# A change to a kernel

A Trainium2 kernel in Tile for eight cores. Each change is traced through the code before it is run; then its result is given, and at the end why.

## The inputs

From the reference program:

~~~python
kernel_name = 'mk_sandwich_d1_jaxref_r4_1a8b54'
~~~

The reference program's inputs, by name, type and shape, before any split over the cores:

~~~text
L0_attn_x: bfloat16 [16, 1024, 256]
L0_attn_w_in: bfloat16 [256, 1024]
L0_attn_conv_w: bfloat16 [512, 1, 4]
L0_attn_conv_b: bfloat16 [512]
L0_attn_w_xproj: bfloat16 [512, 32]
L0_attn_w_dt: bfloat16 [512, 512]
L0_attn_b_dt: bfloat16 [512]
L0_attn_A_log: bfloat16 [512, 16]
L0_attn_D: bfloat16 [512]
L0_attn_w_out: bfloat16 [512, 256]
L0_attn_ln_g: bfloat16 [256]
L0_attn_ln_b: bfloat16 [256]
L0_ffn_Win: bfloat16 [256, 64]
L0_ffn_bin_: bfloat16 [64]
L0_ffn_W1: bfloat16 [64, 16]
L0_ffn_b1: bfloat16 [64, 16]
L0_ffn_W2: bfloat16 [64, 16]
L0_ffn_b2: bfloat16 [64]
L0_ffn_Wout: bfloat16 [64, 256]
L0_ffn_bout: bfloat16 [256]
~~~

## The kernel

This version passes the check below. Lines that stand in the diff are not repeated here, as marked.

~~~python
import contextlib
from concourse import bass, mybir
from concourse.kernels.custom_comms.mesh import tile_mesh_allgather_device
F32 = mybir.dt.float32
BF = mybir.dt.bfloat16
AF = mybir.ActivationFunctionType
OP = mybir.AluOpType
GROUPS = [list(range(8))]
P = 128
L = 1024
# ... lines 11 to 17 stand in the diff
def kernel(tc, ins, outs):
    nc = tc.nc
    V, S, G, T = nc.vector, nc.scalar, nc.gpsimd, nc.tensor
    x = ins["L0_attn_x"]
    out = outs[0]
    with contextlib.ExitStack() as es:
        es.enter_context(nc.allow_non_contiguous_dma(reason="small vectors"))
        es.enter_context(nc.allow_low_precision(reason="bf16 operands"))
        const = es.enter_context(tc.tile_pool(name="const", bufs=1))
        sb = es.enter_context(tc.tile_pool(name="sb", bufs=1))
        psum = es.enter_context(tc.tile_pool(name="psum", bufs=1, space=bass.MemoryType.PSUM))
        dram = es.enter_context(tc.tile_pool(name="dram", bufs=1, space=bass.MemoryType.DRAM))
        ET = mybir.EngineType
# ... lines 31 to 37 stand in the diff
        w_out = const.tile([P, 4, 256], BF, name="w_out")
        Win = const.tile([P, 2, 64], BF, name="Win")
        Wo2 = const.tile([65, 256], BF, name="Wo2")
        W1s = const.tile([64, 16], BF, name="W1s")
# ... lines 42 to 57 stand in the diff
        G.affine_select(
            out=ident[:, :], in_=ident[:, :], pattern=[[1, P]], compare_op=OP.is_equal,
            fill=0.0, base=0, channel_multiplier=-1,
        )
        G.dma_start(cbb[:, 0:4], ins["L0_attn_conv_b"].rearrange("(j p) -> p j", p=P))
        G.dma_start(cbb[:, 4:8], ins["L0_attn_b_dt"].rearrange("(j p) -> p j", p=P))
        nc.sync.dma_start(w_xp[:, :, :], ins["L0_attn_w_xproj"].rearrange("(k p) n -> p k n", p=P))
        nc.sync.dma_start(w_dt[:, :, :], ins["L0_attn_w_dt"].rearrange("(k p) n -> p k n", p=P))
        nc.sync.dma_start(
            Ab[:, :].rearrange("p (j n) -> p j n", n=16), ins["L0_attn_A_log"].rearrange("(j p) n -> p j n", p=P)
# ... lines 68 to 74 stand in the diff
        nc.sync.dma_start(Win[:, :, :], ins["L0_ffn_Win"].rearrange("(k p) n -> p k n", p=P))
        nc.sync.dma_start(Wo2[0:64, :], ins["L0_ffn_Wout"][:, :])
        nc.sync.dma_start(Wo2[64:65, :], ins["L0_ffn_bout"][:].unsqueeze(0))
        nc.sync.dma_start(W1s[:, :], ins["L0_ffn_W1"][:, :])
# ... lines 79 to 88 stand in the diff
        fvf = const.tile([64, 2], F32, name="fvf")
        w2f = const.tile([P, 8], F32, name="w2f")
# ... lines 91 to 97 stand in the diff
                G.memset(sTg[k][64:65, :], 1.0)
                G.memset(gTg[k][64:65, :], 1.0)
            G.affine_select(
                out=W1sel[0:64, :, :], in_=W1s[:, :].unsqueeze(1).to_broadcast([64, 64, 16]),
                pattern=[[1, 64], [0, 16]], compare_op=OP.is_equal, fill=0.0, base=0, channel_multiplier=-1,
            )
        def build_ffn_consts2():
            G.affine_select(
                out=W2sel[:, :, :], in_=w2f[:, :].unsqueeze(2).to_broadcast([P, 8, 64]),
                pattern=[[128, 8], [-16, 64]], compare_op=OP.is_ge, fill=0.0, base=0, channel_multiplier=1,
            )
            G.affine_select(
                out=W2sel[:, :, :], in_=W2sel[:, :, :],
                pattern=[[-128, 8], [16, 64]], compare_op=OP.is_ge, fill=0.0, base=15, channel_multiplier=-1,
# ... lines 112 to 131 stand in the diff
            V.bn_stats(t6[:, :], src)
            V.bn_aggr(dst, t6[:, :])
        def x_stats(b, k0, k1):
            for k in range(k0, k1):
                stats1(st[b]["mv"][:, k, :], x_sb[b][:, k, :])
        def x_r2(b, k0, k1):
            s = st[b]
            rstd(s["r2"][:, k0:k1], s["mv"][:, k0:k1, 1], EPS * EPS / (1.0 + EPS))
            neg_mr(s["nm2"][:, k0:k1], s["mv"][:, k0:k1, 0], s["r2"][:, k0:k1])
        def x_r1(b):
# ... lines 142 to 147 stand in the diff
            if eng is S:
                S.copy(o, i)
            else:
                eng.tensor_copy(o, i)
        def pre_xn(b, h, eng):
            s = st[b]
            s["xn", h] = []
            for k in range(4):
                kk = h * 4 + k
                if k % 2 == 0:
                    xp = sb.tile([P, 2, 256], BF, tag="xn1", bufs=2, name="xn")
                xn = xp[:, k % 2, :]
                eng.tensor_scalar(
                    xn, x_sb[b][:, kk, :], s["r2"][:, kk : kk + 1], s["nm2"][:, kk : kk + 1],
# ... lines 162 to 223 stand in the diff
                    T.matmul(
# ... lines 225 to 255 stand in the diff
            s["u", j, h] = u
# ... lines 257 to 272 stand in the diff
            for key, col, nb in (("dB", n, 17), ("dC", 16 + n, len(MSET) + 1)):
                if key == "dC" and n not in MSET:
                    continue
                if h0 == 0:
                    s[key, n] = sb.tile([P, NB, P], BF, tag=key, bufs=nb, name=key)
                G.affine_select(
                    out=s[key, n][:, k0:k1, :],
                    in_=s["BT"][:, k0:k1, col].unsqueeze(2).to_broadcast([P, k1 - k0, P]),
                    pattern=[[0, k1 - k0], [1, P]], compare_op=OP.is_equal, fill=0.0, base=0, channel_multiplier=-1,
                )
        units = []
        first = {}
        for b in range(2):
            for j in range(4):
                cuts = {(0, 0): (0, 512, 1024), (1, 3): (0, 512, 768, 1024)}.get((b, j), (0, L))
                for t0, t1 in zip(cuts, cuts[1:]):
                    first[b, j, t0] = len(units)
                    units += [(b, j, n, t0, t1) for n in range(16)]
        NU = len(units)
        live = {}
        def width(i):
            return units[i][4] - units[i][3]
        def m_load_c(i):
            b, j, n, t0, t1 = units[i]
            w = t1 - t0
            per = min(2, L // w)
            if n not in DSET or DSET.index(n) % per:
                return
            grp = DSET[DSET.index(n) : DSET.index(n) + per]
            step = grp[1] - grp[0] if len(grp) > 1 else 1
            cb = sb.tile([P, L], BF, tag="cb", bufs=3, name="cb")
            cv = cb[:, 0 : len(grp) * w].rearrange("p (g w) -> p g w", w=w)
            src = st[b]["Cd"][grp[0] : grp[-1] + 1 : step, t0:t1]
            nc.sync.dma_start(cv, src.unsqueeze(0).to_broadcast([P, len(grp), w]))
            for k, m in enumerate(grp):
                live["cb", i + m - n] = cb[:, k * w : k * w + w]
        def m_exp(i):
            b, j, n, t0, t1 = units[i]
            w = t1 - t0
            per = L // w
            if n % per == 0:
                live["at"] = sb.tile([P, L], F32, tag="a", bufs=5, name="a")
            k = n % per
            a = live["at"][:, k * w : k * w + w]
            S.activation(a, st[b]["dt", j][:, t0:t1], AF.Exp, scale=A[:, j * 16 + n : j * 16 + n + 1])
            live["a", i] = a
# ... lines 319 to 325 stand in the diff
                    bp[:, k * P : k * P + P], s["uT", j][:, kk, :], s["dB", n][:, kk, :], start=True, stop=True
                )
            live["b", i] = bp
            assert ("uTd", b, j, (t1 - 1) // H) in live, (i, units[i])
# ... lines 330 to 336 stand in the diff
                V.tensor_copy(hlast[:, b, n : n + 1], h[:, t1 - t0 - 1 : t1 - t0])
            live["h", i] = h
        def m_ch(i):
            b, j, n, t0, t1 = units[i]
# ... lines 341 to 357 stand in the diff
            b, j, n, t0, t1 = units[i]
            s = st[b]
            if n == 0:
                if t0 == 0:
                    s["yg", j] = sb.tile([P, L], BF, tag="yg", bufs=6, name="yg")
                for c0 in range(t0, t1, H):
                    live["y", c0] = ps([P, min(H, t1 - c0)], F32, tag="y1" if c0 == H else "y0", name="y")
            hT, hc = live.pop(("hT", i), None), live.pop(("hc", i), None)
            for c0 in range(t0, t1, H):
                c1 = min(c0 + H, t1)
                y = live["y", c0]
                if n == 0:
                    T.matmul(y[:, :], diagD[:, j, :], s["xb", j][:, c0:c1], start=True, stop=False)
                if hc is not None:
                    T.matmul(y[:, :], ident[:, :], hc[:, c0 - t0 : c1 - t0], start=False, stop=(n == 15))
                else:
                    for k in range((c1 - c0) // P):
                        T.matmul(
                            y[:, k * P : k * P + P], hT[:, (c0 - t0) // P + k, :], s["dC", n][:, c0 // P + k, :],
                            start=False, stop=False,
                        )
        def m_gate(i):
            b, j, n, t0, t1 = units[i]
            s = st[b]
            for c0 in range(t0, t1, H):
                c1 = min(c0 + H, t1)
                V.tensor_tensor(s["yg", j][:, c0:c1], live["y", c0][:, :], s["sz", j][:, c0:c1], op=OP.mult)
        def post(b, g, tail=False, last=False):
            last = last or tail
            s = st[b]
# ... lines 388 to 433 stand in the diff
                    k = k0 + e
                    G.tensor_scalar(
                        W["xh"][:, e, :], x_sb[b][:, k, :], s["r1"][:, k : k + 1], s["nm1"][:, k : k + 1],
# ... lines 437 to 443 stand in the diff
                        T.matmul(
# ... lines 445 to 480 stand in the diff
                    )
                    hr = sb.tile([P, 256], BF, tag="hr", bufs=3, name="hr")
                    if tail and m % 2:
                        V.tensor_scalar(hr[:, :], ph, 0.0, None, op0=OP.max)
                    else:
                        S.activation(hr[:, :], ph, AF.Relu)
                    W["hr", m] = hr
# ... lines 488 to 518 stand in the diff
                    for e in range(2):
                        every = sb.tile([P, 8, 256], BF, tag="a", bufs=5, name="ev")
                        tile_mesh_allgather_device(
                            tc, every[:, :, :], W["ot"][:, e, :], "R p f -> S p R f", replica_groups=GROUPS
                        )
                        nc.sync.dma_start(ov[b, k0 + e], every[:, :, :])
                elif par:
                    W["every"] = dram.tile([P, 8, 1024], BF, tag="every", bufs=3, name="every")
                    tile_mesh_allgather_device(
                        tc, W["every"][:, :, :], s["ot"][:, :, :].rearrange("p a b -> p (a b)"), "R p f -> S p R f",
                        replica_groups=GROUPS,
# ... lines 530 to 582 stand in the diff
        for j in range(4):
            G.tensor_scalar(diagD[:, j, :], ident[:, :], Df[:, j : j + 1], 1.0, op0=OP.mult, op1=OP.mult)
        x_stats(0, 4, 8)
        x_r2(0, 4, 8)
        sched = {}
        locks = set()
        def at(step, *thunks):
            sched.setdefault(step, []).extend(thunks)
        def group(step, thunks, per, pre=None, post_=None):
            k = 0
            for q in range(0, len(thunks), per):
                at(step + k, *thunks[q : q + per])
                locks.add(step + k)
                k += 1
        def lam(f, *a):
            return lambda: f(*a)
        for n in range(2, 16):
# ... lines 600 to 613 stand in the diff
        at(20, lam(x_stats, 1, 0, 4))
        at(21, lam(x_stats, 1, 4, 8), lam(x_r2, 1, 0, 8), lam(x_r1, 0), lam(x_r1, 1))
        group(22, [lam(pre_z, 0, j, h) for j in range(4) for h in range(2)], 2)
        for j in range(1, 4):
            for h in range(2):
                s0 = 26 + 2 * h if j == 1 else 16 * j + 2 + 5 * h
                at(s0, lam(pre_u, 0, j, h, G))
# ... lines 621 to 635 stand in the diff
        group(66, [lam(pre_z, 1, j, h) for j in range(4) for h in range(2)], 3)
        for n in range(16):
            at(66 + n, lam(build_diag, 1, n))
        group(81, [lam(pre_dt, 1, j, h) for j in range(1, 4) for h in range(2)], 2)
        for j in range(4):
            for h in range(2):
                s0 = (0, 86, 100, 114)[j] + 4 * h if j else 68 + 4 * h
                if j == 1:
                    s0 += 1
                at(s0, lam(pre_u, 1, j, h, G))
                at(s0 + 1, lam(pre_uT, 1, j, h, S))
        early = {}
        def seq(thunks, s0):
            hs = 2 * s0 + 1
            for adv, t in thunks:
# ... lines 651 to 665 stand in the diff
        loaded = 0
        gates = {}
        for i in range(-1, NU + 40):
            if i not in locks or i < 0:
                while emitted < NU and cols_e + width(emitted) - cols_s <= CAP + (0 if i < 0 else 0):
                    m_exp(emitted)
                    cols_e += width(emitted)
                    emitted += 1
            while loaded < NU and loaded <= i + 5:
                m_load_c(loaded)
                loaded += 1
            for t in early.pop(i, []):
                t()
            if 0 <= i + 1 < NU:
                m_b(i + 1)
            if 0 <= i < NU:
                assert ("a", i) in live, i
                m_scan(i)
                cols_s += width(i)
            if 0 <= i - 1 < NU:
# ... lines 686 to 696 stand in the diff
~~~

## The check

Each version is built for the chip and then run in the instruction-level simulator with its race detector on. The run must end, and the outputs must be finite and agree with the reference within bounds. A version can fail by a data race, a semaphore race, a deadlock, NaN or inf, wrong values, a read of memory that it has not written, or a refusal by the build. The simulator fills memory that was never written with NaN and refuses most reads of bytes that still belong to an earlier tile. Tile gives a tile its slot at its first write; tiles of one tag take their slots in the order in which the code first writes them, while other ready work may be reordered; a deadlock over slots is found when the kernel is built.

## Change 1, to the kernel above

~~~diff
--- before.py
+++ after.py
@@ -11,7 +11,7 @@
 NB = 8
 H = 512
 EPS = 1e-5
-MSET = (0, 3, 5, 8, 10, 13)
+MSET = (0, 3, 6, 9, 12)
 DSET = tuple(n for n in range(16) if n not in MSET)
 def input_shard_spec():
     return {"L0_attn_x": (("core_a", "core_b", "hbm"), None, None)}
@@ -31,7 +31,10 @@
         es.enter_context(tc.manual_schedule(engines={ET.PE, ET.Activation, ET.DVE, ET.Pool}))
         x_sb = [const.tile([P, NB, 256], BF, name=f"x{b}") for b in range(2)]
         xr = x.rearrange("b (n p) d -> b p n d", p=P)
-        w_in = const.tile([P, 2, 1024], BF, name="w_in")
+        w_z = const.tile([P, 2, 512], BF, name="w_z")
+        W4 = const.tile([P, 4, 2, 512], BF, name="W4")
+        w_x = sb.tile([P, 2, 512], BF, tag="a", bufs=5, name="w_x")
+        cwB = sb.tile([P, 512, 4], BF, tag="a", bufs=5, name="cwB")
         w_in_r = ins["L0_attn_w_in"].rearrange("(k p) n -> p k n", p=P)
         w_xp = const.tile([P, 4, 32], BF, name="w_xp")
         w_dt = const.tile([P, 4, 512], BF, name="w_dt")
@@ -42,16 +45,17 @@
         W1sel = const.tile([65, 64, 16], BF, name="W1sel")
         W2sel = const.tile([P, 8, 64], BF, name="W2sel")
         fv = const.tile([64, 2], BF, name="fv")
-        cwb = const.tile([P, 16], BF, name="cwb")
         gbb = const.tile([P, 4], BF, name="gbb")
         cbb = const.tile([P, 8], BF, name="cbb")
         Ab = const.tile([P, 64], BF, name="Ab")
         Db = const.tile([P, 4], BF, name="Db")
         w2b = const.tile([P, 8], BF, name="w2b")
         nc.sync.dma_start(x_sb[0][:, 0:4, :], xr[0, :, 0:4, :])
-        S.dma_start(cwb[:, :].rearrange("p (j k) -> p j k", k=4), ins["L0_attn_conv_w"].rearrange("(j p) o k -> p j (o k)", p=P))
+        S.dma_start(w_x[:, :, :], w_in_r[:, :, 0:512])
+        nc.sync.dma_start(
+            cwB[:, :, :], ins["L0_attn_conv_w"].rearrange("j o k -> o j k").to_broadcast([P, 512, 4])
+        )
         S.dma_start(gbb[:, 0:2], ins["L0_attn_ln_g"].rearrange("(k p) -> p k", p=P))
-        nc.sync.dma_start(w_in[:, :, 0:512], w_in_r[:, :, 0:512])
         S.dma_start(gbb[:, 2:4], ins["L0_attn_ln_b"].rearrange("(k p) -> p k", p=P))
         ident = const.tile([P, P], BF, name="ident")
         G.memset(ident[:, :], 1.0)
@@ -68,7 +72,7 @@
         )
         nc.sync.dma_start(x_sb[0][:, 4:8, :], xr[0, :, 4:8, :])
         G.dma_start(Db[:, :], ins["L0_attn_D"].rearrange("(j p) -> p j", p=P))
-        nc.sync.dma_start(w_in[:, :, 512:1024], w_in_r[:, :, 512:1024])
+        nc.sync.dma_start(w_z[:, :, :], w_in_r[:, :, 512:1024])
         nc.sync.dma_start(x_sb[1][:, :, :], xr[1])
         G.dma_start(w2b[:, :], ins["L0_ffn_W2"].rearrange("(q m) h -> (m h) q", q=8))
         nc.sync.dma_start(w_out[:, :, :], ins["L0_attn_w_out"].rearrange("(k p) n -> p k n", p=P))
@@ -79,10 +83,8 @@
         nc.sync.dma_start(W1sel[64:65, :, :], ins["L0_ffn_b1"][:, :].unsqueeze(0))
         nc.sync.dma_start(fv[:, 0:1], ins["L0_ffn_bin_"][:].unsqueeze(1))
         nc.sync.dma_start(fv[:, 1:2], ins["L0_ffn_b2"][:].unsqueeze(1))
-        diagW = const.tile([P, 16, P], BF, name="diagW")
         diagD = const.tile([P, 4, P], BF, name="diagD")
         A = const.tile([P, 64], F32, name="A")
-        cwf = const.tile([P, 16], F32, name="cwf")
         gbf = const.tile([P, 4], F32, name="gbf")
         cbf = const.tile([P, 8], F32, name="cbf")
         Df = const.tile([P, 4], F32, name="Df")
@@ -91,7 +93,23 @@
         sTg = [const.tile([65, 256], BF, name=f"sTg{k}") for k in range(2)]
         gTg = [const.tile([65, 256], BF, name=f"gTg{k}") for k in range(2)]
         hlast = const.tile([P, 2, 16], F32, name="hlast")
+        Winc = const.tile([P, 2, 64], BF, name="Winc")
+        ones = const.tile([P, P], BF, name="ones")
+        def center_rows(w):
+            t6 = sb.tile([P, 6], F32, tag="bn6", bufs=8, name="bn6")
+            mv = sb.tile([P, 2], F32, tag="mvw", bufs=2, name="mvw")
+            n = w.shape[0]
+            V.bn_stats(t6[0:n, :], w)
+            V.bn_aggr(mv[0:n, :], t6[0:n, :])
+            V.tensor_scalar(w, w, mv[0:n, 0:1], None, op0=OP.subtract)
+        def center_win():
+            pw = bank()[:, 0:64]
+            for c in range(2):
+                T.matmul(pw, ones[:, :], Win[:, c, :], start=(c == 0), stop=(c == 1))
+            for c in range(2):
+                V.tensor_tensor(Winc[:, c, :], Win[:, c, :], pw, op=OP.subtract)
         def build_ffn_consts():
+            G.memset(ones[:, :], 1.0 / 256)
             G.tensor_copy(w2f[:, :], w2b[:, :])
             G.tensor_copy(fvf[:, :], fv[:, :])
             for k in range(2):
@@ -112,20 +130,31 @@
             )
         st = [dict() for _ in range(2)]
         misc = psum.tile([P, 512], F32, tag="misc", bufs=1, name="misc")
-        trb = misc[:, 0:256].bitcast(BF).rearrange("p (k f) -> p k f", f=P)
         held = []
-        def ps(shape, dt, tag="ps", bufs=1, name="ps"):
+        turn = [0, 0]
+        def ps(shape, dt, tag="ps", name="ps"):
             assert tag != "ps" or not held, held
             return psum.tile(shape, dt, tag=tag, bufs=2 if tag == "b" else 1, name=name)
+        def half():
+            turn[0] ^= 1
+            return misc[:, 256 * turn[0] : 256 * turn[0] + 256]
+        def bank(tag=None):
+            if tag:
+                return psum.tile([P, 512], F32, tag=tag, bufs=2 if tag == "b" else 1, name="bk")[:, :]
+            turn[1] ^= 1
+            if held or turn[1]:
+                return misc[:, :]
+            return ps([P, 512], F32)[:, :]
         for b in range(2):
             s = st[b]
             s["mv"] = const.tile([P, NB, 2], F32, name=f"mv{b}")
-            for key in ("r1", "nm1", "r2", "nm2"):
+            for key in ("r1", "nm1", "r2", "nm2", "nm"):
                 s[key] = const.tile([P, NB], F32, name=f"{key}_{b}")
         def neg_mr(o, mean, r):
-            V.scalar_tensor_tensor(o, mean, -1.0, r, op0=OP.mult, op1=OP.mult)
-        def rstd(o, var, eps):
-            G.tensor_scalar(o, var, eps, 1.0, op0=OP.add, op1=OP.mult)
+            G.tensor_tensor(o, mean, r, op=OP.mult)
+            G.tensor_scalar(o, o, -1.0, 0.0, op0=OP.mult, op1=OP.add)
+        def rstd(o, var, eps, scale=1.0):
+            G.tensor_scalar(o, var, scale, eps, op0=OP.mult, op1=OP.add)
             G.tensor_tensor(o, o, mhalf[:, 0:1].to_broadcast(list(o.shape)), op=OP.pow)
         def stats1(dst, src):
             t6 = sb.tile([P, 6], F32, tag="bn6", bufs=8, name="bn6")
@@ -142,6 +171,7 @@
             s = st[b]
             rstd(s["r1"][:, :], s["mv"][:, :, 1], EPS)
             neg_mr(s["nm1"][:, :], s["mv"][:, :, 0], s["r1"][:, :])
+            G.tensor_scalar(s["nm"][:, :], s["mv"][:, :, 0], -1.0, 0.0, op0=OP.mult, op1=OP.add)
         mhalf = const.tile([P, 1], F32, name="mhalf")
         G.memset(mhalf[:, :], -0.5)
         def copy(eng, o, i):
@@ -162,62 +192,56 @@
                     op0=OP.mult, op1=OP.add,
                 )
                 s["xn", h].append(xn)
-        def pre_xnT(b, h, eng1=S, tag="ps"):
+        def pre_xnT(b, h, eng1=S, tag=None):
             s = st[b]
             if h == 0:
-                s["xnT"] = sb.tile([P, 2, L], BF, tag="xnT", bufs=1, name="xnT")
-            pt = ps([P, 2, H], BF, tag=tag)
+                s["xnT"] = sb.tile([P, 2, 4 + L], BF, tag="xnT", bufs=1, name="xnT")
+                G.memset(s["xnT"][:, :, 0:4], 0.0)
+            pt = bank(tag).bitcast(BF).rearrange("p (c f) -> p c f", c=2)
             for c in range(2):
                 for k in range(4):
                     T.transpose(pt[:, c, k * P : k * P + P], s["xn", h][k][:, c * P : c * P + P], ident[:, :])
-                o = s["xnT"][:, c, h * H : h * H + H]
+                o = s["xnT"][:, c, 4 + h * H : 4 + h * H + H]
                 g_, b_ = gbf[:, c : c + 1], gbf[:, 2 + c : 3 + c]
                 if c == 1 and eng1 is V:
                     V.tensor_scalar(o, pt[:, c, :], g_, b_, op0=OP.mult, op1=OP.add)
                 else:
                     S.activation(o, pt[:, c, :], AF.Identity, scale=g_, bias=b_)
-        def pre_in(b, j, h, eng, tag="ps"):
+        def build_w4(j, eng):
+            for k in range(4):
+                eng.tensor_tensor(
+                    W4[:, k, :, j * P : j * P + P], w_x[:, :, j * P : j * P + P],
+                    cwB[:, j * P : j * P + P, k].unsqueeze(1).to_broadcast([P, 2, P]), op=OP.mult,
+                )
+        def pre_conv(b, j, h, tag=None):
             s = st[b]
             if h == 0:
-                t = sb.tile([P, 4 + L], BF, tag="xbraw", bufs=6, name="xbraw")
-                s["xbraw", j] = t
-                G.memset(t[:, 0:3], 0.0)
-            t = s["xbraw", j]
-            p0 = ps([P, H], F32, tag=tag)
+                s["xb", j] = sb.tile([P, L], BF, tag="xb", bufs=6, name="xb")
+            p1 = bank(tag)
+            for k in range(4):
+                for c in range(2):
+                    T.matmul(
+                        p1, W4[:, k, c, j * P : j * P + P],
+                        s["xnT"][:, c, 1 + h * H + k : 1 + h * H + k + H],
+                        start=(k + c == 0), stop=(k + c == 4),
+                    )
+            S.activation(s["xb", j][:, h * H : h * H + H], p1, AF.Silu, bias=cbf[:, j : j + 1])
+        def pre_z(b, j, h):
+            s = st[b]
+            if h == 0:
+                s["sz", j] = sb.tile([P, L], BF, tag="sz", bufs=5, name="sz")
+            p0 = bank()
             for c in range(2):
                 T.matmul(
-                    p0[:, :], w_in[:, c, j * P : j * P + P], s["xnT"][:, c, h * H : h * H + H],
+                    p0, w_z[:, c, j * P : j * P + P], s["xnT"][:, c, 4 + h * H : 4 + h * H + H],
                     start=(c == 0), stop=(c == 1),
                 )
-            copy(eng, t[:, 3 + h * H : 3 + h * H + H], p0[:, :])
-        def pre_conv(b, j, h, tag="ps"):
-            s = st[b]
-            if h == 0:
-                s["xb", j] = sb.tile([P, L], BF, tag="xb", bufs=6, name="xb")
-            t = s["xbraw", j]
-            p1 = ps([P, H], F32, tag=tag)
-            for k in range(4):
-                T.matmul(
-                    p1[:, :], diagW[:, j * 4 + k, :], t[:, h * H + k : h * H + k + H],
-                    start=(k == 0), stop=(k == 3),
-                )
-            S.activation(s["xb", j][:, h * H : h * H + H], p1[:, :], AF.Silu, bias=cbf[:, j : j + 1])
-        def pre_z(b, j, h):
-            s = st[b]
-            if h == 0:
-                s["sz", j] = sb.tile([P, L], BF, tag="sz", bufs=5, name="sz")
-            p0 = ps([P, H], F32)
-            for c in range(2):
-                T.matmul(
-                    p0[:, :], w_in[:, c, 512 + j * P : 512 + j * P + P], s["xnT"][:, c, h * H : h * H + H],
-                    start=(c == 0), stop=(c == 1),
-                )
-            S.activation(s["sz", j][:, h * H : h * H + H], p0[:, :], AF.Silu)
-        def pre_b(b, h, eng, tag="ps"):
+            S.activation(s["sz", j][:, h * H : h * H + H], p0, AF.Silu)
+        def pre_b(b, h, eng, tag=None):
             s = st[b]
             if h == 0:
                 s["BT"] = sb.tile([P, NB, 32], F32, tag="BT", bufs=2, name="BT")
-            pb = ps([P, 4, 32], F32, tag=tag)
+            pb = bank(tag)[:, 0:128].rearrange("p (k f) -> p k f", f=32)
             for k in range(4):
                 kk = h * 4 + k
                 for j in range(4):
@@ -225,31 +249,31 @@
                         pb[:, k, :], s["xb", j][:, kk * P : kk * P + P], w_xp[:, j, :],
                         start=(j == 0), stop=(j == 3),
                     )
-            copy(eng, s["BT"][:, h * 4 : h * 4 + 4, :], pb[:, :, :])
-        def pre_c(b, h, eng, tag="ps"):
+            copy(eng, s["BT"][:, h * 4 : h * 4 + 4, :], pb)
+        def pre_c(b, h, eng, tag=None):
             s = st[b]
             if h == 0:
                 s["Cd"] = dram.tile([16, L], BF, name=f"Cd{b}")
-            pc = ps([16, H], F32, tag=tag)
+            pc = bank(tag)[0:16, :]
             for j in range(4):
                 T.matmul(
-                    pc[:, :], w_xp[:, j, 16:32], s["xb", j][:, h * H : h * H + H],
+                    pc, w_xp[:, j, 16:32], s["xb", j][:, h * H : h * H + H],
                     start=(j == 0), stop=(j == 3),
                 )
             cs = sb.tile([16, H], BF, tag="u", bufs=3, name="cs")
-            copy(eng, cs[:, :], pc[:, :])
+            copy(eng, cs[:, :], pc)
             nc.sync.dma_start(s["Cd"][:, h * H : h * H + H], cs[:, :])
-        def pre_dt(b, j, h, tag="ps"):
+        def pre_dt(b, j, h, tag=None):
             s = st[b]
             if h == 0:
                 s["dt", j] = sb.tile([P, L], BF, tag="dt", bufs=4, name="dt")
-            p0 = ps([P, H], F32, tag=tag)
+            p0 = bank(tag)
             for k in range(4):
                 T.matmul(
-                    p0[:, :], w_dt[:, k, j * P : j * P + P], s["xb", k][:, h * H : h * H + H],
+                    p0, w_dt[:, k, j * P : j * P + P], s["xb", k][:, h * H : h * H + H],
                     start=(k == 0), stop=(k == 3),
                 )
-            S.activation(s["dt", j][:, h * H : h * H + H], p0[:, :], AF.Softplus, bias=cbf[:, 4 + j : 5 + j])
+            S.activation(s["dt", j][:, h * H : h * H + H], p0, AF.Softplus, bias=cbf[:, 4 + j : 5 + j])
         def pre_u(b, j, h, eng):
             s = st[b]
             u = sb.tile([P, H], BF, tag="u", bufs=3, name="u")
@@ -257,16 +281,16 @@
             eng.tensor_tensor(
                 u[:, :], s["dt", j][:, h * H : h * H + H], s["xb", j][:, h * H : h * H + H], op=OP.mult
             )
-        def pre_uT(b, j, h, eng, tag="ps"):
+        def pre_uT(b, j, h, eng, tag=None):
             s = st[b]
             if h == 0:
                 s["uT", j] = sb.tile([P, NB, P], BF, tag="uT", bufs=3, name="uT")
-            pt = ps([P, 4, P], BF, tag=tag)
+            pt = bank(tag)[:, 0:256].bitcast(BF).rearrange("p (k f) -> p k f", f=P)
             u = s["u", j, h]
             live["uTd", b, j, h] = 1
             for k in range(4):
                 T.transpose(pt[:, k, :], u[:, k * P : k * P + P], ident[:, :])
-            copy(eng, s["uT", j][:, h * 4 : h * 4 + 4, :], pt[:, :, :])
+            copy(eng, s["uT", j][:, h * 4 : h * 4 + 4, :], pt)
         def build_diag(b, n, h0=0, h1=2):
             s = st[b]
             k0, k1 = h0 * 4, h1 * 4
@@ -319,7 +343,7 @@
         def m_b(i):
             b, j, n, t0, t1 = units[i]
             s = st[b]
-            bp = ps([P, t1 - t0], F32, tag="b", bufs=2, name="bp")
+            bp = ps([P, t1 - t0], F32, tag="b", name="bp")
             for k in range((t1 - t0) // P):
                 kk = t0 // P + k
                 T.matmul(
@@ -330,7 +354,7 @@
         def m_scan(i):
             b, j, n, t0, t1 = units[i]
             a, bp = live.pop(("a", i)), live.pop(("b", i))
-            h = sb.tile([P, t1 - t0], BF, tag="h", bufs=4, name="h")
+            h = sb.tile([P, t1 - t0], BF, tag="h", bufs=5, name="h")
             init = 0.0 if t0 == 0 else hlast[:, b, n : n + 1]
             V.tensor_tensor_scan(out=h[:, :], data0=a, data1=bp[:, :], initial=init, op0=OP.mult, op1=OP.add)
             if t1 < L:
@@ -341,17 +365,17 @@
             w = t1 - t0
             h = live.pop(("h", i))
             if n in MSET:
-                hT = sb.tile([P, w // P, P], BF, tag="hT", bufs=2, name="hT")
+                hT = sb.tile([P, w // P, P], BF, tag="hT", bufs=3, name="hT")
                 for q in range(0, w // P, 4):
                     q1 = min(q + 4, w // P)
-                    pt = trb
+                    pt = half().bitcast(BF).rearrange("p (k f) -> p k f", f=P)
                     for k in range(q, q1):
                         T.transpose(pt[:, k - q, :], h[:, k * P : k * P + P], ident[:, :])
                     copy(S, hT[:, q:q1, :], pt[:, 0 : q1 - q, :])
                 live["hT", i] = hT
             else:
                 cb = live.pop(("cb", i))
-                hc = sb.tile([P, w], BF, tag="hc", bufs=3, name="hc")
+                hc = sb.tile([P, w], BF, tag="hc", bufs=4, name="hc")
                 G.tensor_tensor(hc[:, :], h[:, :], cb, op=OP.mult)
                 live["hc", i] = hc
         def m_sum(i):
@@ -388,46 +412,30 @@
             W = {}
             par = g % 2
             E = V if tail else G
-            tag = "b" if tail else "ps"
             k0 = 2 * g
-            def pp(shape, dt, name="pp"):
-                assert tail or not held, (b, g, held)
-                return psum.tile(shape, dt, tag=tag, bufs=2 if tail else 1, name=name)
-            def coef(mv, key):
-                r = sb.tile([P, 2, 2], F32, tag="ro", bufs=6, name="ro")
-                rstd(r[:, :, 0], mv[:, :, 1], EPS)
-                neg_mr(r[:, :, 1], mv[:, :, 0], r[:, :, 0])
-                W[key] = r
-            def stats(src, key):
-                mv = sb.tile([P, 2, 2], F32, tag="mvp", bufs=6, name="mvp")
+            def hold():
+                if tail:
+                    return ps([P, 512], F32, tag="b")[:, :]
+                t = ps([P, 512], F32)[:, :]
+                held.append((b, g))
+                return t
+            def free():
+                if not tail:
+                    held.clear()
+            def squares(src, key, eps, bias=None):
+                ss = sb.tile([P, 4], F32, tag="ss", bufs=6, name="ss")
                 for e in range(2):
-                    stats1(mv[:, e, :], src[:, e, :])
-                coef(mv, key)
-            def evac(key, p):
-                if tail:
-                    W[key] = p
-                else:
-                    t = sb.tile([P, 4 + L], BF, tag="xbraw", bufs=6, name="on")
-                    W[key] = t[:, 0:1024].bitcast(F32).rearrange("p (e f) -> p e f", e=2)
-                    S.copy(W[key][:, :, :], p[:, :, :])
-            def norm(src, key):
-                r = W[key]
-                if not tail:
-                    for e in range(2):
-                        G.tensor_scalar(
-                            src[:, e, :], src[:, e, :], r[:, e, 0:1], r[:, e, 1:2], op0=OP.mult, op1=OP.add
-                        )
-                    W["on"] = src
-                    return
-                on = sb.tile([P, 2, 256], F32, tag="on", bufs=2, name="on")
+                    jk = sb.tile([P, 256], BF, tag="junk", bufs=2, name="jk")
+                    S.activation(
+                        jk[:, :], src[:, e, :], AF.Square, bias=bias[e] if bias else 0.0, accum_out=ss[:, e : e + 1]
+                    )
+                rstd(ss[:, 2:4], ss[:, 0:2], eps, 1.0 / 256)
+                W[key] = ss[:, 2:4]
+            def add_scaled(o, src, r, other):
                 for e in range(2):
-                    if tail and e:
-                        V.tensor_scalar(
-                            on[:, e, :], src[:, e, :], r[:, e, 0:1], r[:, e, 1:2], op0=OP.mult, op1=OP.add
-                        )
-                    else:
-                        S.activation(on[:, e, :], src[:, e, :], AF.Identity, scale=r[:, e, 0:1], bias=r[:, e, 1:2])
-                W["on"] = on
+                    V.scalar_tensor_tensor(
+                        o[:, e, :], src[:, e, :], r[:, e : e + 1], other[:, e, :], op0=OP.mult, op1=OP.add
+                    )
             def s_xh():
                 W["xh"] = sb.tile([P, 2, 256], BF, tag="xh", bufs=2, name="xh")
                 for e in range(2):
@@ -437,7 +445,7 @@
                         op0=OP.mult, op1=OP.add,
                     )
             def s_out():
-                p = pp([P, 2, 256], F32)
+                p = hold().rearrange("p (e f) -> p e f", e=2)
                 for e in range(2):
                     k = k0 + e
                     for j in range(4):
@@ -445,36 +453,40 @@
                             p[:, e, :], s["yg", j][:, k * P : k * P + P], w_out[:, j, :], start=(j == 0), stop=False
                         )
                     T.matmul(p[:, e, :], ident[:, :], W["xh"][:, e, :], start=False, stop=True)
-                evac("po", p)
+                squares(p, "ro", EPS)
+                W["po"] = p
             def s_x1():
-                W["x1"] = W["on"]
-                if tail:
-                    for e in range(2):
-                        V.tensor_tensor(W["x1"][:, e, :], W["on"][:, e, :], x_sb[b][:, k0 + e, :], op=OP.add)
-                else:
-                    E.tensor_tensor(W["x1"][:, :, :], W["on"][:, :, :], x_sb[b][:, k0 : k0 + 2, :], op=OP.add)
-            def s_xn():
-                W["xn"] = sb.tile([P, 2, 256], BF, tag="xn1", bufs=2, name="xn1")
-                r = W["r1"]
+                W["x1"] = sb.tile([P, 2, 256], BF, tag="x1", bufs=3, name="x1")
+                add_scaled(W["x1"], W["po"], W["ro"], x_sb[b][:, k0 : k0 + 2, :])
+                free()
+            def s_r1():
+                squares(W["x1"], "r1", EPS, [s["nm"][:, k0 + e : k0 + e + 1] for e in range(2)])
+                W["dr"] = sb.tile([P, 2, P], BF, tag="dr", bufs=2, name="dr")
                 for e in range(2):
                     E.tensor_scalar(
-                        W["xn"][:, e, :], W["x1"][:, e, :], r[:, e, 0:1], r[:, e, 1:2], op0=OP.mult, op1=OP.add
+                        W["dr"][:, e, :], ident[:, :], W["r1"][:, e : e + 1], 1.0, op0=OP.mult, op1=OP.mult
                     )
             def s_tr():
-                pt = pp([P, 2, 256], BF)
+                p = ps([P, 512], F32, tag="b")[:, :] if tail else misc[:, :]
+                pt = p.rearrange("p (c f) -> p c f", c=2)
                 for e in range(2):
                     for c in range(2):
-                        T.transpose(pt[:, c, e * P : e * P + P], W["xn"][:, e, c * P : c * P + P], ident[:, :])
+                        T.matmul(
+                            pt[:, c, e * P : e * P + P], W["x1"][:, e, c * P : c * P + P], W["dr"][:, e, :],
+                            start=True, stop=True,
+                        )
                 W["x1T"] = sb.tile([P, 2, 256], BF, tag="x1T", bufs=1, name="x1T")
-                S.copy(W["x1T"][:, :, :], pt[:, :, :])
+                S.copy(W["x1T"][:, :, :], pt)
             def s_in():
-                psn = pp([64, 256], F32)
+                psn = ps([64, 256], F32, tag="b")[:, :] if tail else half()[0:64, :]
                 for c in range(2):
-                    T.matmul(psn[:, :], Win[:, c, :], W["x1T"][:, c, :], start=(c == 0), stop=(c == 1))
-                S.activation(sTg[par][0:64, :], psn[:, :], AF.Identity, bias=fvf[:, 0:1])
+                    T.matmul(psn, Winc[:, c, :], W["x1T"][:, c, :], start=(c == 0), stop=(c == 1))
+                S.activation(sTg[par][0:64, :], psn, AF.Identity, bias=fvf[:, 0:1])
             def s_ph(m):
                 def f():
-                    ph = pp([P, 256], F32)[:, :] if tail else misc[:, 256:512]
+                    if m == 0:
+                        W["pg"] = ps([64, 256], F32, tag="y0")[:, :] if tail else hold()[0:64, 0:256]
+                    ph = ps([P, 256], F32, tag="b")[:, :] if tail else half()
                     T.matmul(
                         ph, W1sel[:, :, :].rearrange("p a b -> p (a b)")[:, m * P : m * P + P], sTg[par][:, :],
                         start=True, stop=True,
@@ -488,31 +500,23 @@
                 return f
             def s_pg(m):
                 def f():
-                    if m == 0:
-                        W["pg"] = ps([64, 256], F32, tag="y0" if tail else "ps")
-                        held.append((b, g))
-                    T.matmul(W["pg"][:, :], W2sel[:, m, :], W["hr", m][:, :], start=(m == 0), stop=(m == 7))
+                    T.matmul(W["pg"], W2sel[:, m, :], W["hr", m][:, :], start=(m == 0), stop=(m == 7))
                 return f
             def s_g():
-                held.clear()
-                S.activation(gTg[par][0:64, :], W["pg"][:, :], AF.Identity, bias=fvf[:, 1:2])
+                S.activation(gTg[par][0:64, :], W["pg"], AF.Identity, bias=fvf[:, 1:2])
+                free()
             def s_o2():
-                p = pp([P, 2, 256], F32)
+                p = hold().rearrange("p (e f) -> p e f", e=2)
                 for e in range(2):
                     T.matmul(p[:, e, :], gTg[par][:, e * P : e * P + P], Wo2[:, :], start=True, stop=True)
-                evac("po2", p)
+                squares(p, "r2", EPS)
+                W["po2"] = p
             def s_ot():
-                if not tail:
-                    if g % 2 == 0 or last:
-                        s["ot"] = sb.tile([P, 4, 256], BF, tag="ot", bufs=2, name="ot")
-                    W["ot"] = s["ot"][:, 2 * par : 2 * par + 2, :]
-                    E.tensor_tensor(
-                        s["ot"][:, 2 * par : 2 * par + 2, :], W["on"][:, :, :], W["x1"][:, :, :], op=OP.add
-                    )
-                else:
-                    W["ot"] = sb.tile([P, 4, 256], BF, tag="ot", bufs=2, name="ot")
-                    for e in range(2):
-                        V.tensor_tensor(W["ot"][:, e, :], W["on"][:, e, :], W["x1"][:, e, :], op=OP.add)
+                if par == 0 or last:
+                    s["ot"] = sb.tile([P, 4, 256], BF, tag="ot", bufs=2, name="ot")
+                W["ot"] = s["ot"][:, 2 * par : 2 * par + 2, :]
+                add_scaled(W["ot"], W["po2"], W["r2"], W["x1"])
+                free()
             ov = out.rearrange("(r b) (n p) d -> b n p r d", b=2, p=P)
             def s_send():
                 if last:
@@ -530,53 +534,42 @@
                     )
             def s_store(e):
                 def f():
-                    if par and not tail:
+                    if par and not last:
                         nc.sync.dma_start(ov[b, k0 - 2 + e], W["every"][:, :, e * 256 : e * 256 + 256])
                 return f
-            th = [
-                (2, s_xh), (2, s_out), (2, lambda: stats(W["po"], "ro")), (2, lambda: norm(W["po"], "ro")), (2, s_x1),
-                (2, lambda: stats(W["x1"], "r1")), (2, s_xn), (2, s_tr), (2, s_in), (1, s_ph(0)),
-            ]
+            th = [(2, s_xh), (2, s_out), (2, s_x1), (2, s_r1), (2, s_tr), (2, s_in), (1, s_ph(0))]
             for m in range(1, 8):
                 th.append((1, lambda m=m: (s_ph(m)(), s_pg(m - 1)())))
-            th += [
-                (2, lambda: (s_pg(7)(), s_g())), (2, s_o2), (2, lambda: stats(W["po2"], "r2")),
-                (2, lambda: norm(W["po2"], "r2")), (2, s_ot), (2, s_send),
-            ]
+            th += [(2, lambda: (s_pg(7)(), s_g())), (2, s_o2), (2, s_ot), (2, s_send)]
             if not last:
                 th += [(2, s_store(e)) for e in range(4)]
             return th
+        warm = ps([P, P], F32, tag="y1", name="warm")
+        for _ in range(60):
+            T.matmul(warm[:, :], ident[:, :], ident[:, :], start=True, stop=True)
+        S.activation(A[:, 0:1], mhalf[:, 0:1], AF.Exp)
         x_stats(0, 0, 4)
         x_r2(0, 0, 4)
+        G.tensor_scalar(gbf[:, 0:2], gbb[:, 0:2], (1.0 + EPS) ** -0.5, 0.0, op0=OP.mult, op1=OP.add)
+        G.tensor_copy(gbf[:, 2:4], gbb[:, 2:4])
+        build_w4(0, V)
         pre_xn(0, 0, V)
-        V.tensor_copy(cwf[:, :], cwb[:, :])
-        V.tensor_scalar(gbf[:, 0:2], gbb[:, 0:2], (1.0 + EPS) ** -0.5, None, op0=OP.mult)
-        V.tensor_copy(gbf[:, 2:4], gbb[:, 2:4])
-        for q in range(4):
-            V.tensor_scalar(diagW[:, q, :], ident[:, :], cwf[:, q : q + 1], None, op0=OP.mult)
-        warm = ps([P, P], F32, tag="y1", name="warm")
-        for _ in range(40):
-            T.matmul(warm[:, :], ident[:, :], ident[:, :], start=True, stop=True)
-        pre_xnT(0, 0, V)
-        S.activation(A[:, :], Ab[:, :], AF.Exp)
+        build_w4(2, G)
+        pre_xnT(0, 0, V, tag="b")
+        build_w4(1, V)
+        build_w4(3, G)
+        S.preload_act_table_set("silu_and_others")
         G.tensor_copy(cbf[:, :], cbb[:, :])
-        G.tensor_copy(Df[:, :], Db[:, :])
-        G.tensor_scalar(A[:, :], A[:, :], -1.0, 1.0, op0=OP.mult, op1=OP.mult)
-        S.preload_act_table_set("silu_and_others")
         for j in range(4):
-            pre_in(0, j, 0, V if j % 2 == 0 else S, tag=("ps", "y0")[j % 2])
-            if j < 3:
-                for q in range(4 * j + 4, 4 * j + 8):
-                    V.tensor_scalar(diagW[:, q, :], ident[:, :], cwf[:, q : q + 1], None, op0=OP.mult)
-            if j >= 1:
-                pre_conv(0, j - 1, 0, tag="b")
-        pre_conv(0, 3, 0, tag="b")
+            pre_conv(0, j, 0, tag="b")
         S.preload_act_table_set("softplus_and_others")
         pre_dt(0, 0, 0)
-        S.preload_act_table_set("exp_and_others")
+        S.activation(A[:, :], Ab[:, :], AF.Exp)
+        G.tensor_copy(Df[:, :], Db[:, :])
         pre_b(0, 0, V, tag="y0")
+        G.tensor_scalar(A[:, :], A[:, :], -1.0, 0.0, op0=OP.mult, op1=OP.add)
         pre_u(0, 0, 0, V)
-        pre_uT(0, 0, 0, V, tag="ps")
+        pre_uT(0, 0, 0, V)
         pre_c(0, 0, V, tag="y1")
         for n in range(2):
             build_diag(0, n, 0, 1)
@@ -600,14 +593,12 @@
             at(n - 2, lam(build_diag, 0, n, 0, 1))
         at(0, lam(pre_xn, 0, 1, V))
         at(1, lam(pre_xnT, 0, 1, V))
-        for j in range(4):
-            at(2 + j // 2, lam(pre_in, 0, j, 1, V if j % 2 else S, ("ps", "y1")[j % 2]))
-        group(4, [lam(pre_conv, 0, j, 1, ("ps", "y1")[j % 2]) for j in range(4)], 2)
-        group(6, [lam(pre_dt, 0, 0, 1, "ps")] + [lam(pre_dt, 0, j, 0, ("ps", "y1")[j % 2]) for j in range(1, 4)], 1)
-        at(6, lam(pre_b, 0, 1, V, "y1"))
-        at(7, lam(pre_c, 0, 1, V, "ps"))
-        at(10, lam(pre_u, 0, 0, 1, V))
-        at(12, lam(pre_uT, 0, 0, 1, S, "y1"))
+        group(3, [lam(pre_conv, 0, j, 1, ("ps", "y1")[j % 2]) for j in range(4)], 2)
+        group(5, [lam(pre_dt, 0, 0, 1, "ps")] + [lam(pre_dt, 0, j, 0, ("ps", "y1")[j % 2]) for j in range(1, 4)], 1)
+        at(5, lam(pre_b, 0, 1, V, "y1"))
+        at(6, lam(pre_c, 0, 1, V, "ps"))
+        at(9, lam(pre_u, 0, 0, 1, V))
+        at(11, lam(pre_uT, 0, 0, 1, S, "ps"))
         group(16, [lam(pre_dt, 0, j, 1) for j in range(1, 4)], 1)
         for n in range(16):
             at(12 + n, lam(build_diag, 0, n, 1, 2))
@@ -621,15 +612,15 @@
                 at(s0 + 1, lam(pre_uT, 0, j, h, S))
         at(34, build_ffn_consts)
         at(36, build_ffn_consts2)
+        for j in range(4):
+            at(30 + j, lam(center_rows, w_out[:, j, :]))
+        at(35, lam(center_rows, Wo2[:, :]), center_win)
         at(36, lam(pre_xn, 1, 0, G))
         at(37, lam(pre_xnT, 1, 0))
         at(38, lam(pre_xn, 1, 1, G))
         at(39, lam(pre_xnT, 1, 1))
-        for j in range(4):
-            for h in range(2):
-                at(40 + 2 * j + h, lam(pre_in, 1, j, h, S))
-        group(44, [lam(pre_conv, 1, j, h) for j in range(2) for h in range(2)], 2)
-        group(52, [lam(pre_conv, 1, j, h) for j in range(2, 4) for h in range(2)], 2)
+        group(42, [lam(pre_conv, 1, j, h) for j in range(2) for h in range(2)], 2)
+        group(48, [lam(pre_conv, 1, j, h) for j in range(2, 4) for h in range(2)], 2)
         group(56, [lam(pre_dt, 1, 0, h) for h in range(2)], 1)
         at(60, lam(pre_b, 1, 0, S), lam(pre_c, 1, 0, S))
         at(61, lam(pre_b, 1, 1, S), lam(pre_c, 1, 1, S))
@@ -651,15 +642,13 @@
                 (sched if hs % 2 else early).setdefault(hs // 2, []).append(t)
                 hs += adv
         for g in range(4):
-            th = post(0, g)
-            seq(th[:2], 84 + 3 * g)
-            seq(th[2:], 88 + 14 * g)
-        for g, sa, sc in ((0, 147, 150), (1, 149, 160), (2, 165, 171)):
-            th = post(1, g, last=(g == 2))
-            seq(th[:2], sa)
-            seq(th[2:], sc)
-        seq(post(1, 3, True), 179)
+            seq(post(0, g), 86 + 12 * g)
+        for g, sa in ((0, 149), (1, 160)):
+            seq(post(1, g), sa)
+        seq(post(1, 2, last=True), 171)
+        seq(post(1, 3, True), 181)
         CAP = 4 * L
+        LAG = 5
         emitted = 0
         cols_e = 0
         cols_s = 0
@@ -686,11 +675,11 @@
                 m_ch(i - 1)
             if i in gates:
                 m_gate(gates.pop(i))
-            if 0 <= i - 3 < NU:
-                m_sum(i - 3)
-                u = units[i - 3]
+            if 0 <= i - LAG < NU:
+                m_sum(i - LAG)
+                u = units[i - LAG]
                 if u[2] == 15:
-                    gates[i + 1 if (u[0], u[1], u[3]) != (0, 0, 0) else 28] = i - 3
+                    gates[i + 1 if (u[0], u[1], u[3]) != (0, 0, 0) else 30] = i - LAG
             for t in sched.pop(i, []):
                 t()
         assert not sched and not early, sorted(sched)
~~~

### Trace

1. Hunks in order.
 - `MSET` drops from six to five entries, so `DSET` grows to eleven. The tags `cb`, `dC`, `hT` and `hc` follow.
 - `w_in` splits into `w_z` and `w_x`; `cwB` and `W4` are new, and `w_x` and `cwB` carry tag `a`. `cwb`, `cwf` and `diagW` go.
 - `Winc`, `ones`, `center_rows` and `center_win` are new.
 - PSUM: `half()` and `bank()` share `misc` and tag `ps`.
 - `rstd` and `neg_mr` move to Pool; `nm` is new.
 - `xnT` gets 4 pad columns; `pre_in` and `xbraw` go; `pre_conv` uses `W4`.
 - `h`, `hT`, `hc` become 5, 3, 4 buffers, and the lag of `m_sum` becomes 5.
 - `post` is rewritten with `hold`, `free`, `squares` and `add_scaled`. The prologue and schedule steps move.

2. Convolution algebra. Old data began at column 3 and tap k read `h*H + k`. New data begins at column 4 and tap k reads `1 + h*H + k`, the same sample. For h=0, k=3 the read is 4..515, inside the first half. For h=1, k=0 it starts at 513, already written. Column 0 is never read, and 1..3 are zeroed by `G.memset(s["xnT"][:, :, 0:4], 0.0)`. `start=(k + c == 0)` holds only at (0,0), and `stop=(k + c == 4)` only at (3,1). Scaling weight columns by the tap commutes with the product, so the values match.

3. Is `W4` complete before use? `build_w4` is called for j = 0, 2, 1, 3 before the first `pre_conv`. Its operands are all SBUF with shape [P,2,P], legal on V and G. `w_x` and `cwB` are filled by the two DMAs at the top. The DMA source [1,512,4] broadcast to [P,512,4] repeats only the source, which is allowed.

4. Tag `a` has 5 slots, two of them taken by `w_x` and `cwB`. At i=-1 `CAP` is 4096 columns, so eight 512-wide units use 4 tiles. The fourth waits for `w_x`, whose last reader `build_w4(3, G)` is earlier in code and waits on no exponential. No cycle forms.

5. Lag 5 against buffers. At step i, `m_ch(i-1)` precedes `m_sum(i-5)`, so units i-5..i-1 are open. With `MSET` 0,3,6,9,12 the window 11..15 holds 11,13,14,15, which is 4 `hc`; 13,14,15,0,1 also gives 4. The most `hT` in five units is 2. The buffers 4 and 3 suffice. `h` is consumed one step after its scan.

6. `dC` has `len(MSET) + 1` = 6 slots. Batch 1 is built at 66+n. (1,0) takes the sixth; (1,3) at 69 needs (0,0), last read by unit 64, summed at 69. `m_sum` runs before the `sched` thunks of a step, so the read is earlier in code. The pairs 72/unit 67, 75/unit 70 and 78/unit 73 match likewise. `dB` reuse trails `m_b` by several steps.

7. `cb`: pairs for narrow units are (1,2),(4,5),(7,8),(10,11),(13,14), and (15) alone. The lone group gets `step` 1 and one w-wide slice. The pairs have stride 1. Every non-M unit gets a `live["cb", ...]` entry. Cd's second half is written at step 6, while unit 16 loads at step 11.

8. Lock steps 3..8 stop emission. After step 2 starts, units 0..9 exist (2*512+4096 columns), so the assert at step 8 holds. Unit 16 is emitted at step 9, after `pre_dt(0,0,1)` at step 5. Locks 42–43 and 48–49 follow a four-unit lead. `xb` has 6 slots: (1,2) at 48 needs (0,0), last read at the sum of unit 16, step 21; (1,3) at 49 needs (0,1), last read at step 37.

9. PSUM capacity: `b` is [P,1024] F32 twice, 4 banks; `misc`, `ps`, `y0`, `y1` one each. The total is 8. The Trainium skill's PSUM page says a starting matmul clears the bits of the whole bank × quadrants. Could a `half()` transpose break an open sum in `misc`? Every sum that can land in `misc` (`pre_conv`, `pre_z`, `pre_dt`, `pre_b`, `pre_c`, `s_in`, `center_win`) is issued whole inside one thunk. The long sums lie elsewhere: `pg` sits in the held `ps` bank, or in `y0` for the tail, and the `y` sums in `y0` and `y1`. Sums issued one after another in a bank are safe on the in-order PE here, since every matmul operand starts at partition 0 and so shares one row tile.

10. Does `assert tag != "ps" or not held` fire? In half steps from the start, a post holds at +2, frees at +4, holds at +12, frees at +20, holds at +22, frees at +24. The spacing of 12 steps gives the next hold at +26. For batch 1, start 149 frees at 323 and start 160 holds at 323. Both are in `sched[161]`, and the earlier post was appended first, so `s_ot` precedes `s_out`. The same holds at 345. The tail never uses `ps`. Other `bank()` calls go to `misc` while held; explicit `ps` tags appear only by step 11.

11. Gates. The exception at 30 for unit 15 follows `pre_z` at 22, and `y0` is not retaken until unit 32 sums at 37, where `m_gate` runs first. Unit 79 is gated at 85, and `s_out` runs at 87. Unit 143 is gated at 149, output at 150. Unit 159 is gated at 165, output at 172. Unit 175 is gated at 181, tail output at 182.

12. Are the means really zero, now that `squares` does not subtract one? Each `w_out` row and all 65 rows of `Wo2` are centred over 256 features, and `xh` is normalised. So `po` and `po2` have mean zero up to bf16 rounding. `x1` then has the mean of x, and `squares` adds `nm`, written by `x_r1` at 21 for both batches. `Winc` subtracts the column mean using `ones` = 1/256, set at 34 before 35. `x1ᵀ·diag(r1)` with `Winc` equals the normalised product. Centring at 30–35 precedes the first read at 87.

13. Operand legality. `add_scaled` reads one PSUM tensor, and so does `center_win`; the PSUM page allows at most one on VectorE. Pool instructions touch only `ss`, `dr`, `mv` and other SBUF tiles. `accum_out` is F32 `ss[:, e:e+1]`, and `rstd` reads columns 0:2 after both are written. `rstd` now computes `var*scale + eps`, and the default scale 1.0 keeps its other callers right.

14. `ot`: g=2 gets a new tile by `par == 0`, g=3 by `last`. The tail's unwritten half is not sent, since only `W["ot"][:, e, :]` goes out. `x1` has 3 buffers with at most two posts open. The last thunk is at half step 389, step 194, below 216, so `assert not sched and not early` holds. SBUF shrinks: six `xbraw` tiles (about 12 KiB), `diagW` and `on` go, outweighing `W4`, `x1` and the extra buffers.

15. Weighing. No slot cycle, unwritten read or illegal operand was found. The riskiest new access is the shared use of `misc` beside the held bank; `if held or turn[1]: return misc[:, :]` with whole sums per thunk closes it. The remaining doubt is bf16 rounding of `W4` and the centred weights. A pass is forecast.

Verdict before the run: it passes the check (chance of passing: 82 in 100).

### Result

The version deadlocked.

~~~text
concourse.bass_interp.DeadlockException: Deadlock detected!
Tile dC_2372 (needed by I-2373, InstTensorScalarAffineSelect from kernel.py::302) is waiting for a slot of tag 'dC' (without tag= or offset=, a tile's tag is its name) of pool 'sb' (bufs=6); all of that tag's slots are held by dC_2264, dC_392, dC_471, dC_546, dC_658, dC_738.
Tile cb_2340 (needed by I-2341, InstDMACopy from kernel.py::330) is waiting for a slot of tag 'cb' (without tag= or offset=, a tile's tag is its name) of pool 'sb' (bufs=3); all of that tag's slots are held by cb_2183, cb_2232, cb_2266.
Tile sz_2320 (needed by I-2324, InstActivation from kernel.py::239) is waiting for a slot of tag 'sz' (without tag= or offset=, a tile's tag is its name) of pool 'sb' (bufs=5); all of that tag's slots are held by sz_1046, sz_1065, sz_2249, sz_2257, sz_2286.
Tile y_2358 (needed by I-2360, InstMatmult from kernel.py::394) is waiting for a slot of tag 'y0' of pool 'psum' (bufs=1); all of that tag's slots are held by y_1869.
If the tiles on a line above must be live at the same time, raise bufs= for their tag or give some of them another tag.
Core 0, ins I-2327, InstActivation from kernel.py::239 deadlocked waiting for instruction I-2324, InstActivation from kernel.py::239 to start in instruction I-2327
Core 0, ins I-2333, InstActivation from kernel.py::341 deadlocked waiting for instruction I-2327, InstActivation from kernel.py::239 to start in instruction I-2333
Core 0, ins I-2335, InstActivation from kernel.py::341 deadlocked waiting for instruction I-2333, InstActivation from kernel.py::341 to start in instruction I-2335
Core 0, ins I-2337, InstActivation from kernel.py::341 deadlocked waiting for instruction I-2335, InstActivation from kernel.py::341 to start in instruction I-2337
Core 0, ins I-2352, InstTensorScalarPtr from kernel.py::359 deadlocked waiting for instruction I-2333, InstActivation from kernel.py::341 to complete in instruction I-2352
[cut]
~~~

## Trying a fix

`sz_2320`, needed by I-2324, is the `sz` tile of (1,3). The five slots hold (0,2), (0,3) and (1,0) to (1,2). `group(66, ...)` puts `pre_z(1, 3, 0)` in step 68. Its slot is freed by the gate of unit 63. `LAG = 5` moves that unit's sum from step 66 to 68 and its gate from 67 to 69. Locks 66 to 68 stop emission at unit 68, so the exponential of unit 69 stands on ScalarE behind the blocked I-2327. The scan of unit 69 waits for it, ahead of the gate on VectorE. The `y0`, `dC` and `cb` lines follow from that; the message is cut after I-2352. The repair must place the write after the gate. Starting the group at 67 does so without a sixth `sz` tile. The printed `dC`, `hc`, `hT` and `xb` releases precede their reuse.

~~~diff
--- before.py
+++ after.py
@@ -625,5 +625,5 @@
         at(60, lam(pre_b, 1, 0, S), lam(pre_c, 1, 0, S))
         at(61, lam(pre_b, 1, 1, S), lam(pre_c, 1, 1, S))
-        group(66, [lam(pre_z, 1, j, h) for j in range(4) for h in range(2)], 3)
+        group(67, [lam(pre_z, 1, j, h) for j in range(4) for h in range(2)], 3)
         for n in range(16):
             at(66 + n, lam(build_diag, 1, n))
~~~

The fourth `sz` write moves to the thunks of step 69, after that step's gate. The locks become 67 to 69. Step 66 emits through unit 69, so every scan in the locked steps has its exponential ahead of the blocked activation, and the assert holds. No buffer is added, and the first new gate that needs `sz` comes at 101. A fault that the deadlock hid, in the rewritten `post` or in bf16 accuracy, is the remaining risk. Chance of passing: 77 in 100.

The patched version passed the check.

The run confirms that starting the group at 67 removes the cycle, and that the rewritten `post` and the bf16 weights stay within the bounds. The patched version was not run on a chip. The patch cures the fault for the check and keeps the whole change. It gives up early placement: each `pre_z` thunk of batch 1 and its lock come one step later. The write of (1,3) now shares step 69 with the gate, so a longer `LAG` would put the gate behind the write again. The try says that the repair must place the write after the gate, which is too strict: a sixth `sz` tile would also take away this wait.

## Why change 1 failed

A write that reuses a slot must stand later in code than the slot's last reader, or nothing that feeds that reader may stand behind the write on the engine that it blocks. Here such work does stand behind it on ScalarE: the exponential that the VectorE scan in front of the gate needs.

The original kernel had the same `group(66` and the same five `sz` buffers, but it summed `i - 3`. Unit 63 was therefore gated at step 67, one step before the write at step 68.

On a chip. The build stops while the instructions are being ordered, so no program exists and nothing reaches a chip.

The trace in hindsight. No step counted the slots of tag `sz`. Step 5 recounted `hc`, `hT` and `h` for the new lag, step 6 recounted `dC`, and step 11 listed gates for units 15, 79, 143, 159 and 175. Unit 63 is missing there. Apart from placing unit 15's gate after `pre_z`, step 11 tested gates only against `y0` and the output reads of `yg`, although `m_gate` also reads `s["sz", j][:, c0:c1]`. Step 8 traced locks 3–8, 42–43 and 48–49 but stopped before 66–68.

It was assumed without checking that an unchanged group with an unchanged buffer count stays safe when its release moves two steps. The printed code gives the sum: `bufs=5` less four batch-0 tiles leaves one, so (1,1), (1,2) and (1,3) reuse (0,0), (0,1) and (0,2). The last is released at 63 + 5 + 1 = 69, one step after the write. Step 15's "No slot cycle" therefore did not follow; the patched version makes the two steps equal, with the gate first in code.

Two smaller slips had no part in the fault. Step 1 says that `rstd` moves to Pool, but its old instructions were already `G` calls, and only `neg_mr` moves. Step 7 says that unit 16 loads at step 11, but its n is 0, which is in `MSET`, so the first load of that range is for unit 17 at step 12.

To carry over. When a change delays a pipeline stage, recompute the release step of every tag that the stage or a later stage tied to it reads, including tags the diff does not resize, and compare it with the scheduled first write of the next tile. Then check whether the engine held by that write must also feed the release, here through exponentials postponed by lock steps.
